# A change to a kernel

A Trainium2 kernel in raw Bass. Each change is traced through the code before it is run; then its result is given, and at the end why.

## The inputs

From the reference program:

~~~python
kernel_name = 'mk_macaron_d1_jaxref_r8_4761d8'
_drawn_inputs = setup_inputs
def setup_inputs(seed: int=0):
    np.random.seed(seed)
    _w = jnp.asarray
    def _L0_attn_setup():
        import jax, jax.numpy as jnp
        import numpy as np
        B, S, D = (2, 256, 256)
        H = 16
        HD = D // H
        key = jax.random.key(seed)
        ks = jax.random.split(key, 6)
        s = 1.0 / np.sqrt(D)
        return {'inputs': jax.random.normal(ks[0], (B, S, D), dtype=jnp.float32), 'w_q': jax.random.normal(ks[1], (D, D), dtype=jnp.float32) * s, 'w_k': jax.random.normal(ks[2], (D, D), dtype=jnp.float32) * s, 'w_v': jax.random.normal(ks[3], (D, D), dtype=jnp.float32) * s, 'w_o': jax.random.normal(ks[4], (D, D), dtype=jnp.float32) * s, 'b_o': jax.random.normal(ks[5], (D,), dtype=jnp.float32) * 0.02}
    _L0_attn_in = _L0_attn_setup()
    def _L0_ffn_setup():
        import jax, jax.numpy as jnp
        import numpy as np
        NUM_EXPERTS = 8
        TOP_K = 2
        key = jax.random.key(seed)
        ks = jax.random.split(key, 5)
        B, L, D, H = (2, 256, 256, 512)
        return {'layer_input': jax.random.normal(ks[0], (B, L, D), jnp.float32), 'router_weight': jax.random.normal(ks[1], (NUM_EXPERTS, D), jnp.float32) * 0.02, 'w_in': jax.random.normal(ks[2], (NUM_EXPERTS, 2 * H, D), jnp.float32) * 0.02, 'w_out': jax.random.normal(ks[3], (NUM_EXPERTS, D, H), jnp.float32) * 0.02, 'bias': jax.random.normal(ks[4], (D,), jnp.float32) * 0.02}
    _L0_ffn_in = _L0_ffn_setup()
    _d = {'L0_attn_inputs': _L0_attn_in['inputs'], 'L0_attn_w_q': _L0_attn_in['w_q'], 'L0_attn_w_k': _L0_attn_in['w_k'], 'L0_attn_w_v': _L0_attn_in['w_v'], 'L0_attn_w_o': _L0_attn_in['w_o'], 'L0_attn_b_o': _L0_attn_in['b_o'], 'L0_ffn_router_weight': _L0_ffn_in['router_weight'], 'L0_ffn_w_in': _L0_ffn_in['w_in'], 'L0_ffn_w_out': _L0_ffn_in['w_out'], 'L0_ffn_bias': _L0_ffn_in['bias']}
    _x0 = _d['L0_attn_inputs']
    _d['L0_attn_inputs'] = jax.random.normal(jax.random.fold_in(jax.random.key(seed), 1), (4, 256, 256), dtype=_x0.dtype)
    del _x0
    return _d
def setup_inputs(seed=0):
    import zlib
    import numpy as np
    out = dict(_drawn_inputs(seed))
    spreads = {}
    factors = {'L0_attn_b_o': 2.732,
     'L0_ffn_router_weight': 3.912,
     'L0_ffn_w_in': 3.387,
     'L0_ffn_w_out': 3.394}
    for name, (base, spread) in spreads.items():
        noise = np.random.default_rng([zlib.crc32(name.encode()), seed]).standard_normal(out[name].shape)
        drawn = base * np.exp(spread * noise) if base else spread * noise
        out[name] = jnp.asarray(drawn.astype(out[name].dtype))
    for name, factor in factors.items():
        out[name] = (out[name] * factor).astype(out[name].dtype)
    return out
~~~

## The kernel

This version passes the check below. Parts that the changes do not touch are left out, as marked.

~~~python
from contextlib import ExitStack
import numpy as np
import concourse.bass as bass
from concourse import mybir
ALU = mybir.AluOpType
ACT = mybir.ActivationFunctionType
F32 = mybir.dt.float32
F16 = mybir.dt.float16
BF16 = mybir.dt.bfloat16
I32 = mybir.dt.int32
U32 = mybir.dt.uint32
F32R = mybir.dt.float32r
AX_X = mybir.AxisListType.X
P = 128
BATCH, SEQ, D = 4, 256, 256
T = BATCH * SEQ
TILES = T // P
DK = D // P
E, TOPK, H = 8, 2, 512
HK = H // P
HEADS, HD = 16, 16
HPC = P // HD
HPAIRS = HEADS // 2
# ... lines 24 to 32 stand in the diff
SCATTERED = BLOCKS - LAST
S_EVEN, S_ODD = (SCATTERED + 1) // 2, SCATTERED // 2
ACC_BANK = (7, 5, 3, 2)
PE_ROWS = (((1, 1), (2, 1), (3, 1), (3, 0)), ((1, 1), (2, 1), (3, 1)))
DVE_ROWS = tuple(tuple((i, k) for i in range(T // P // 2) for k in range(TOPK) if (i, k) not in rows) for rows in PE_ROWS)
# ... lines 38 to 43 left out
AFTER = PEELED + 2 * LOOPED
EARLY = 3
CONSTS = 18
# ... lines 47 to 56 stand in the diff
WARM_LN = (5, 1, 0, 0)
TPAIRS = TILES // 2
EPS = 1e-5
def build(nc, x_in, wq_in, wk_in, wv_in, wo_in, bo_in, wr_in, win_in, wout_in, bias_in, out):
    with ExitStack() as ctx:
        def sb(name, shape, dt=F32):
            return ctx.enter_context(nc.sbuf_tensor(name, shape, dt))
        def sem(name):
            return ctx.enter_context(nc.semaphore(name))
        bank = [ctx.enter_context(nc.psum_tensor(f"bank{i}", [P, 512], F32)) for i in range(8)]
        gate_dram = nc.dram_tensor("gate_scratch", (TOPK * T, 1), F32, kind="Internal").ap()
        xn_dram = nc.dram_tensor("xn_scratch", (T, D), F32, kind="Internal").ap()
        y_dram = nc.dram_tensor("y_scratch", (TOPK * T + BLOCKS * P, D), F32, kind="Internal").ap()
# ... lines 70 to 72 left out
        w_lo = sb("w_lo", [P, E, DK, 2 * H], F32R)
        with ExitStack() as room:
            slot_hot = [room.enter_context(nc.sbuf_tensor(f"slot_hot{k}", [P, TILES, P], F32R)) for k in range(LAST)]
# ... lines 76 to 101 stand in the diff
            gT_lo = room_sb("gT_lo", [P, HK, P], F32R)
            wo_hi = [room_sb(f"wo_hi{u}", [P, HK, D], F32R) for u in range(2)]
            wo_lo = room_sb("wo_lo", [P, HK, D], F32R)
            gated_last = [room_sb(f"gated_last{part}", [P, D], F32R) for part in range(2)]
        with ExitStack() as room:
            gated_before = [room_sb("gated_before0", [P, D], F32R), room_sb("y_place", [P, D]),
                            room_sb("gated_before1", [P, D], F32R)]
        gated_rows = [gated_before[0::2], gated_last]
        arena = sb("arena", [P, 2 * 2 * D + 2 * H + 2 * HK * P + 3 * HK * D + 2 * D])
        def view(base, at, shape, dt=F32, names="abc"):
# ... lines 112 to 120 left out
        xn, at = view(arena, 0, [TILES, D])
        xn_late = view(arena, at, [TILES, D])[0]
        xnT, at = view(arena, at, [DK, T])
# ... lines 124 to 127 left out
        at = 0
# ... lines 129 to 131 left out
        sa, at = view(arena, at, [H])
        g, at = view(arena, at, [H])
# ... lines 134 to 140 left out
        ident_b = sb("ident_b", [P, P], BF16)
        neg_mask = sb("neg_mask", [P, P], BF16)
        before = sb("before", [P, P], F16)
# ... lines 144 to 189 left out
        neg_max = [sb(f"neg_max{u}", [P, 2, 2]) for u in range(2)]
        row_sum = placed[:, :, :, :].rearrange("p k i e -> p (k i e)")\
            .rearrange("p (b q h) -> p b q h", b=BATCH, q=2)
        inv_sum = sb("inv_sum", [P, 2, HEADS])
# ... lines 194 to 196 left out
        attn_w_loaded = sem("attn_w_loaded")
# ... lines 198 to 214 left out
        x_added = sem("x_added")
# ... lines 216 to 248 left out
        gated_lo_ready = sem("gated_lo_ready")
        spread_done = sem("spread_done")
        scattered = [sem(f"scattered{u}") for u in range(2)]
# ... lines 252 to 258 stand in the diff
        qk_ready = sem("qk_ready")
        tail_scored = sem("tail_scored")
        head_scored = sem("head_scored")
        tail_max_done = sem("tail_max_done")
        head_max_done = sem("head_max_done")
# ... lines 264 to 270 stand in the diff
        ctxT_done = sem("ctxT_done")
        ctxT_ready = sem("ctxT_ready")
        o_done = sem("o_done")
# ... lines 274 to 278 left out
        def y_bank(j):
            return 1 if isinstance(j, int) and j == BLOCKS - 1 else 6
# ... lines 281 to 286 stand in the diff
            return ap.unsqueeze(axis).to_broadcast(shape)
        x_rows = x_in.rearrange("b (j p) d -> p (b j) d", p=P)
# ... lines 289 to 293 left out
        def _(sp):
            for i in range(TPAIRS):
                rows = slice(2 * i, 2 * i + 2)
                sp.dma_start(x[:, rows, :], x_rows[:, rows, :]).then_inc(x_loaded[i], 16)
            sp.dma_start(wr[:, :, :], wr_in.rearrange("(k p) e -> p k e", p=P)).then_inc(router_loaded, 16)
            def load_w_out(e):
                sp.dma_start(w_out[:, e, :, :], wout_in[e].rearrange("(k p) n -> p k n", p=P)).then_inc(wout_loaded[e], 16)
            def pass_on_w_out():
# ... lines 302 to 307 stand in the diff
                load_w_in(e)
            load_w_out(0)
            load_w_out(1)
            load_w_in(EARLY)
            for parity in range(2):
                sp.wait_ge(gathered[parity], 16)
            load_w_out(2)
            for e in range(EARLY + 1, E):
                load_w_in(e)
                load_w_out(e - 1)
                sp.wait_ge(win_loaded[e - 1], 16)
            load_w_out(E - 1)
# ... lines 320 to 342 stand in the diff
                        if e == E // 2:
                            sp.wait_ge(gathered[0], 16 * (EVEN + 1))
                            sp.wait_ge(gathered[1], 16 * (ODD + 1))
                        load_w_out(e)
                    pass_on_w_out()
                sp.wait_ge(slots_ready, f + 1)
                sp.dma_start(gate_rows, gate[:, :, :].rearrange("p k i -> p (k i)")).then_inc(gates_stored, 16)
                sp.wait_ge(rows_zeroed, 16 * LAST * (f + 1))
                sp.wait_ge(scattered[0], 16 * S_EVEN * (f + 1))
                sp.wait_ge(scattered[1], 16 * S_ODD * (f + 1))
                for i in range(TPAIRS):
                    for k in range(TOPK):
                        sp.dma_start(y_in[:, 2 * i:2 * i + 2, k, :], y_rows[:, k, 2 * i:2 * i + 2, :])\
# ... lines 356 to 363 stand in the diff
            sp.wait_ge(out_stored, 16 * TPAIRS)
        @block.gpsimd
        def _(pool):
# ... lines 367 to 371 left out
            def iota(t, pattern, base, mult):
# ... lines 373 to 376 left out
            def inverse_root(phase, first=0, pairs=1):
                pool.wait_ge(var_ready, TPAIRS * phase + first + pairs)
                some = slice(2 * first, 2 * (first + pairs))
                pool.tensor_tensor(rstd[:, some], var_eps[:, some], minus_half[:, some], ALU.pow).then_inc(rstd_ready, pairs)
# ... lines 381 to 404 left out
            def add_bias(phase, b, first=0, pairs=TPAIRS):
                pool.wait_ge(xn_ready, TILES * phase + 2 * (first + pairs))
                rows = x[:, 2 * first:2 * (first + pairs), :]
                pool.tensor_tensor(rows, rows, bc(b[:, :], 1, [P, 2 * pairs, D]), ALU.add).then_inc(bias_added, pairs)
# ... lines 409 to 476 left out
        def _(act):
# ... lines 478 to 520 left out
            def copy_y(f, j, u, scatters_before):
# ... lines 522 to 526 left out
                act.activation(y[u][:, :], bank[6][:, 0:D], ACT.Copy).then_inc(y_copied, 1)
# ... lines 528 to 533 left out
            def ffn(f):
# ... lines 535 to 545 left out
                act.activation(e1[:, :], gap[:, :], ACT.Exp).then_inc(e1_ready, 1)
# ... lines 547 to 581 left out
            scale_rows(0)
            act.activation(e1[:, :], gap[:, :], ACT.Exp)
# ... lines 584 to 602 stand in the diff
                reach(act, probsT_done, 2 * (g - 2) + 2)
                for hh in range(2):
                    act.activation(probs[u][:, hh, 1:3, :],
                                   bank[u][:, hh * SEQ:(hh + 1) * SEQ].rearrange("p (k t) -> p k t", k=2), ACT.Exp,
                                   bias=neg_max[u][:, 1, hh:hh + 1],
                                   accum_out=row_sum[:, b, 1, head(p, hh):head(p, hh) + 1]).then_inc(tail_probs_ready, 1)
            def exp_head(g):
# ... lines 610 to 646 stand in the diff
                        copy_context((n - DIVIDE_LAG - 1) // HPAIRS)
                    if n >= QPAIRS + 1:
                        turn_out(2, (n - QPAIRS - 1,))
                turn_out(2, (TPAIRS - 2,))
                copy_context(BATCH - 1)
# ... lines 652 to 655 left out
        def _(dve):
# ... lines 657 to 663 left out
            def measure(phase, i):
# ... lines 665 to 671 left out
                dve.tensor_scalar(var_eps[:, two], mv[:, two, 1], EPS, None, ALU.add).then_inc(var_ready, 1)
            def scale(phase, i):
                to = xn_late if phase == 2 else xn
# ... lines 675 to 684 left out
            def split_low(e):
                for half in range(DK):
                    dve.wait_ge(w_hi_ready, DK * e + half + 1)
                    dve.tensor_tensor(w_lo[:, e, half, :], w_raw[:, e, half, :], w_hi[:, e, half, :].bitcast(F32),
                                      ALU.subtract).then_inc(w_lo_ready, 1)
            def route(f):
                for n, tiles in enumerate((range(TILES - 2), range(TILES - 2, TILES))):
# ... lines 692 to 700 left out
                    both = [P, TOPK, len(tiles), E]
# ... lines 702 to 705 left out
                dve.tensor_tensor(chosen[:, :, :], choice[:, 0, :, :], choice[:, 1, :, :], ALU.add).then_inc(chosen_ready, 1)
                dve.tensor_tensor(gap[:, :], best[:, :, 1], best[:, :, 0], ALU.subtract).then_inc(gap_ready, 1)
                both = [P, TOPK, TILES, E]
                pairs = "p k i e -> p (k i) e"
# ... lines 710 to 814 left out
            def settle(f, i):
# ... lines 816 to 820 left out
                dve.tensor_tensor(two, two, bank[ACC_BANK[i]][:, :], ALU.add).then_inc(x_added, 2)
            def settle_all(f):
                settle(f, 0)
                for i in range(TPAIRS):
                    if f == 0:
                        dve.wait_ge(x_added, 2 * i + 2)
# ... lines 827 to 833 left out
                    if f == 0:
# ... lines 835 to 841 left out
                        dve.tensor_scalar(var_eps[:, two], mv[:, two, 1], EPS, None, ALU.add).then_inc(var_ready, 1)
            def ffn(f):
# ... lines 844 to 850 left out
                first = expert(0)
# ... lines 852 to 879 left out
                settle_all(f)
            normalise(0)
# ... lines 882 to 893 stand in the diff
                reach(dve, tail_probs_ready, 2 * (g - 2) + 2)
                dve.tensor_reduce(neg_max[u][:, 1, :], bank[u][:, :].rearrange("p (h k) -> p h k", h=2),
                                  AX_X, ALU.max, negate=True).then_inc(tail_max_done, 1)
            def max_head(g):
# ... lines 898 to 919 stand in the diff
                rows = x[:, 2 * b:2 * b + 2, :]
                dve.tensor_tensor(rows, rows, bank[7][:, :].rearrange("p (q d) -> p q d", q=2), ALU.add)\
# ... lines 922 to 927 left out
            def sum_up(first, pairs):
                dve.wait_ge(stats_done, first + pairs)
                tiles = slice(2 * first, 2 * (first + pairs))
                for t in range(2 * first, 2 * (first + pairs)):
                    ins = dve.bn_aggr(mv[:, t, :], stats[:, t, :])
                then(ins)
# ... lines 934 to 953 stand in the diff
                        sum_up(0, BATCH - 1)
# ... lines 955 to 960 stand in the diff
            measure_batch(BATCH - 1)
            sum_up(TPAIRS - 1, 1)
            scale(2, TPAIRS - 1)
            ffn(1)
        @block.tensor
        def _(pe):
            def warm(n, into=5):
                for _ in range(n):
                    pe.matmul(bank[into][:, :], ones[:, :], bc(ones[:, :], 1, [P, 512 // P, P]), start=True, stop=True)
            def turn(phase, pairs=range(TPAIRS)):
                source = xn_late if phase == 2 else xn
                for pair in pairs:
# ... lines 973 to 975 left out
                    for k in range(DK):
                        for i in range(2):
                            at = k * 256 + i * P
                            last = pe.transpose(bank[pair % 2][:, at:at + P], source[:, 2 * pair + i, k * P:(k + 1) * P],
                                                ident[:, :])
                    last.then_inc(xnT_in_psum, 1)
            def score_experts(f, pairs):
                source = xnT_late if f else xnT
                for pair in pairs:
                    pe.wait_ge(xnT_ready, 8 * f + pair + 1)
                    for i in (2 * pair, 2 * pair + 1):
                        for k in range(DK):
                            last = pe.matmul(bank[LBANK[pair == TPAIRS - 1]][:, i * E:(i + 1) * E], source[:, k, i * P:(i + 1) * P], wr[:, k, :],
                                             start=(k == 0), stop=(k == DK - 1))
                    if pair >= TPAIRS - 2:
                        last.then_inc(logits_done, 1)
            def route(f):
# ... lines 993 to 1000 left out
                for i in range(TILES):
                    last = pe.matmul(bank[6][:, 0:E], ones[:, :], chosen[:, i, :], start=(i == 0), stop=(i == TILES - 1))
                last.then_inc(ranks_done, 1)
                warm(WARM_RANKS[f])
                pe.wait_ge(hot_ready, f + 1)
                for q in range(PAIRS):
                    last = pe.matmul(bank[7][:, 0:BLOCKS], row_hot[:, q, :], blk_pair[:, q, :], start=(q == 0),
                                     stop=(q == PAIRS - 1))
                last.then_inc(pairs_done, 1)
            def turn_block(f, j, u, gathers):
# ... lines 1011 to 1013 left out
                for k in range(DK):
                    last = pe.transpose(bank[5][:, k * P:(k + 1) * P], xb[u][:, k * P:(k + 1) * P], ident[:, :])
                last.then_inc(xT_in_psum, 1)
            def expert(j):
                return pe.value_load(block_expert[0:1, bass.ds(j, 1)], min_val=0, max_val=E - 1)
            def project(f, j, u, half, e):
# ... lines 1020 to 1025 left out
                for part, (tok, wts) in enumerate(((xT_hi, w_hi), (xT_lo, w_hi), (xT_hi, w_lo))):
# ... lines 1027 to 1032 left out
                    for k in range(DK):
                        last = pe.matmul(bank[2 * half + u][:, :], tok[u][:, k, :],
# ... lines 1035 to 1055 left out
            def spread(f, j):
# ... lines 1057 to 1060 left out
                for i in range(TPAIRS):
                    for t in (2 * i, 2 * i + 1):
                        for part, rows in enumerate(gated_rows[k]):
                            last = pe.matmul(acc(t), slot_hot[k][:, t, :], rows[:, :], start=(k == 0 and part == 0 and t % 2 == 0),
# ... lines 1065 to 1069 left out
            def add_scaled(f):
                for n, (i, k) in enumerate(PE_ROWS[f]):
                    pe.wait_ge(y_scaled, f * len(PE_ROWS[0]) + n + 1)
                    last_of = all(pair != i for pair, _ in PE_ROWS[f][n + 1:])
                    for t in (2 * i, 2 * i + 1):
                        last = pe.matmul(acc(t), ident[:, :], y_in[:, t, k, :], start=False, stop=(last_of and t % 2 == 1),
                                         skip_group_check=True)
                    if last_of:
                        last.then_inc(spread_done, 1)
            def ffn(f):
# ... lines 1080 to 1097 left out
                first = expert(0)
                project(f, 0, 0, 0, first)
                project(f, 0, 0, 1, first)
                second = expert(1)
# ... lines 1102 to 1126 left out
            pe.wait_ge(const_step, IDENT_CONSTS)
            warm(WARM_START)
            ffn(0)
# ... lines 1130 to 1136 stand in the diff
                pe.wait_ge(xnT_ready, TPAIRS + b + 1)
                if kk >= CHUNK_AHEAD and c:
# ... lines 1139 to 1144 stand in the diff
                                         start=(k == 0), stop=(k == DK - 1))
                last.then_inc(qk_done, 1)
# ... lines 1147 to 1201 stand in the diff
                if b < BATCH - 1:
                    pe.wait_ge(qk_ready, min(DK * (b + 2) + 1, CHUNKS))
                else:
                    pe.wait_ge(attn_added, b)
                for c in range(DK):
                    for qt in range(2):
                        heads = ctxv[:, qt, c * HPC:(c + 1) * HPC, :].rearrange("p h d -> p (h d)")
                        last = pe.transpose(bank[7][:, c * SEQ + qt * P:c * SEQ + (qt + 1) * P], heads, ident[:, :])
# ... lines 1210 to 1215 stand in the diff
                                         start=(c == 0), stop=(c == DK - 1))
# ... lines 1217 to 1240 stand in the diff
                        turn_context((n - DIVIDE_LAG - 1) // HPAIRS)
                    if n > DIVIDE_LAG + 1 and (n - DIVIDE_LAG - 2) % HPAIRS == 0:
                        project_out((n - DIVIDE_LAG - 2) // HPAIRS)
                    if n >= QPAIRS + 1:
                        turn(2, (n - QPAIRS - 1,))
                pe.wait_ge(attn_added, BATCH - 1)
# ... lines 1247 to 1281 left out
~~~

## The check

Each version is built for the chip and then run in the instruction-level simulator with its race detector on. The run must end, and the outputs must be finite and agree with the reference within bounds. A version can fail by a data race, a semaphore race, a deadlock, NaN or inf, wrong values, a read of memory that it has not written, or a refusal by the build. The simulator fills memory that was never written with NaN and refuses most reads of bytes that still belong to an earlier tile. The race detector takes semaphore waits and drains, with what follows from them, as order. Queue order serves between TensorE's matmuls and transposes, except in the row-tile case below; on another engine it does not order a compute instruction's write after an earlier compute instruction's read, whatever the distance. It also counts as data races, when nothing orders them, two engines on one PSUM bank and 32-partition quadrant, reads included; two matmuls from different row tiles of one tiling mode into one bank and quadrant; and two Pool instructions in which different Q7 cores both read or both write the same 16 partitions, the cores being counted from each operand's start partition. A wait on an engine's compute instruction covers its earlier compute instructions. Most reads of SBUF or PSUM bytes last written under another tensor's name are refused, padding included.

## Change 1, to the kernel above

~~~diff
--- before.py
+++ after.py
@@ -24,9 +24,9 @@
 CPAIRS = HPC // 2
 CHUNKS = BATCH * DK
 QPAIRS = BATCH * HPAIRS
-GROUP, STACK = P // 2, 3
+GROUP, STACK = P // 2, 4
 GROUP_HEADS = HPC // 2
-HEAD_KEYS = SEQ
+P_SCALE = 2.0 ** 15
 BLOCKS = (TOPK * T + E * (P - 1)) // P
 EVEN, ODD = (BLOCKS + 1) // 2, BLOCKS // 2
 LAST = 2
@@ -47,10 +47,11 @@
 IDENT_CONSTS = 3
 CHUNK_AHEAD = 5
 VBANK = (6, 4, 5, 3)
-HBANK = (2, 6)
+VTILES, VSLOTS = 6, 2
 LBANK = (3, 2)
 TURN_LAG, WEIGH_LAG = 2, 3
-DIVIDE_LAG = HPAIRS - 1 + WEIGH_LAG + 1
+LATE_VALUES = HPAIRS - 1 + WEIGH_LAG
+DIVIDE_LAG = LATE_VALUES + 1
 WARM_START, WARM_RANKS, WARM_PLAN, WARM_TURNED = 12, (11, 18), (6, 6), (4, 4)
 WARM_CONTEXT, WARM_SCORES, WARM_LAST = 4, 7, 3
 WARM_TURN = (5, 3)
@@ -76,26 +77,27 @@
         with ExitStack() as room:
             def room_sb(name, shape, dt=F32):
                 return room.enter_context(nc.sbuf_tensor(name, shape, dt))
-            v = room_sb("v", [P, TILES, HEADS, HD])
+            v = room_sb("v", [P, VTILES, HEADS, 3 * HD], BF16)
             stacks = [None] * DK
             with ExitStack() as inner_room:
                 stacks[0] = [inner_room.enter_context(nc.sbuf_tensor(f"{name}_stack0", [P, GROUP_HEADS, SEQ], F32R))
                              for name in ("q", "k")]
             xnT_late = room_sb("xnT_late", [P, DK, T])
             stacks[1] = [room_sb(f"{name}_stack1", [P, GROUP_HEADS, SEQ], F32R) for name in ("q", "k")]
-            wq, wk, wv, wo = [room_sb(name, [P, DK, D]) for name in ("wq", "wk", "wv", "wo")]
+            wq, wk, wv = [room_sb(name, [P, DK, D]) for name in ("wq", "wk", "wv")]
         w_out = sb("w_out", [P, E, HK, D])
         ctxT = wv
         xT_hi = [sb(f"xT_hi{u}", [P, DK, P], F32R) for u in range(2)]
         xT_lo = [sb(f"xT_lo{u}", [P, DK, P], F32R) for u in range(2)]
-        q_hi, q_lo = xT_hi, xT_lo
+        (q_hi, k_hi), (q_lo, k_lo) = xT_hi, xT_lo
         with ExitStack() as room:
-            pT = [room_sb(f"pT{u}", [P, 3, P]) for u in range(4)]
+            pT_hi = [room_sb(f"pT_hi{u}", [P, 3, P], F16) for u in range(4)]
+            pT_lo = [room_sb(f"pT_lo{u}", [P, 3, P], F16) for u in range(4)]
             ctxv = room_sb("ctxv", [P, 2, HEADS, HD])
             room_sb("xnT_place", [P, DK, T])
             probs = [room_sb(f"probs{u}", [P, 2, 3, P]) for u in range(2)]
-            k_hi = room_sb("k_hi", [P, DK, SEQ], F32R)
-            k_lo = room_sb("k_lo", [P, DK, SEQ], F32R)
+            wo = room_sb("wo", [P, DK, D])
+            v_rest = [room_sb(f"v_rest{u}", [P, HEADS, HD]) for u in range(VSLOTS)]
         with ExitStack() as room:
             room_sb("block_place", [P, 2 * 2 * D + 2 * H])
             gT_hi = room_sb("gT_hi", [P, HK, P], F32R)
@@ -252,7 +254,8 @@
         v_done = sem("v_done")
         v_ready = sem("v_ready")
         qk_done = sem("qk_done")
-        stacked = [[sem(f"stacked{c}{g}") for g in range(2)] for c in range(DK)]
+        stacked = [sem(f"stacked{c}") for c in range(DK)]
+        wo_loaded = sem("wo_loaded")
         qk_hi_ready = sem("qk_hi_ready")
         k_hi_ready = sem("k_hi_ready")
         k_lo_ready = sem("k_lo_ready")
@@ -264,7 +267,12 @@
         head_probs_ready = sem("head_probs_ready")
         tail_probs_ready = sem("tail_probs_ready")
         probsT_done = sem("probsT_done")
-        pT_ready = [sem(f"pT_ready{hh}") for hh in range(2)]
+        v_first_ready = sem("v_first_ready")
+        v_rest_ready = sem("v_rest_ready")
+        v_second_ready = sem("v_second_ready")
+        pT_hi_ready = [sem(f"pT_hi_ready{hh}") for hh in range(2)]
+        pT_lo_ready = sem("pT_lo_ready")
+        ctx_summed = sem("ctx_summed")
         pv_done = sem("pv_done")
         sums_inverted = sem("sums_inverted")
         ctx_ready = sem("ctx_ready")
@@ -281,6 +289,12 @@
         def reach(eng, signal, count):
             if not isinstance(count, int) or count > 0:
                 eng.wait_ge(signal, count)
+        def dve_high(g):
+            return g % 2 == 1
+        def value_place(t):
+            if t >= VTILES:
+                return bank[7][:, (t - VTILES) * D:(t - VTILES + 1) * D]
+            return bank[VBANK[t % 4]][:, 0:D]
         def head(p, hh):
             return p // CPAIRS * HPC + p % 2 * GROUP_HEADS + p % CPAIRS // 2 * 2 + hh
         def bc(ap, axis, shape):
@@ -302,6 +316,9 @@
                 for e in range(E):
                     sp.wait_ge(wout_loaded[e], 32)
                     sp.sem_inc(wout_ready)
+            def load_weights(pairs, loaded):
+                for dst, src in pairs:
+                    sp.dma_start(dst[:, :, :], src.rearrange("(k p) n -> p k n", p=P)).then_inc(loaded, 16)
             def load_w_in(e):
                 sp.dma_start(w_raw[:, e, :, :], win_in[e].rearrange("(k p) n -> p k n", p=P)).then_inc(win_loaded[e], 16)
             for e in range(EARLY):
@@ -320,23 +337,27 @@
             for dst, src in ((bias_half, bias_in), (bo, bo_in)):
                 sp.dma_start(dst[:, :], src.partition_broadcast(P)).then_inc(bias_loaded, 16)
             def stack(kk):
-                c = kk % DK
-                q_stack, k_stack = stacks[c]
+                to_q, to_k = [part[:, :, :].bitcast(F32) for part in stacks[kk % DK]]
                 sp.wait_ge(k_hi_ready, kk + 1)
+                if kk >= DK:
+                    sp.wait_ge(head_scored, CPAIRS * (kk - DK + 1))
+                for n in (0, 2):
+                    sp.dma_start(to_k[n:P:STACK, :, :], k_hi[:, :, :].bitcast(F32)).then_inc(stacked[kk % DK], 16)
+                sp.wait_ge(qk_hi_ready, kk + 1)
+                for n in (0, 1):
+                    sp.dma_start(to_q[n:P:STACK, :, :], q_hi[:, :, :].bitcast(F32)).then_inc(stacked[kk % DK], 16)
+                sp.wait_ge(k_lo_ready, kk + 1)
+                for n in (1, 3):
+                    sp.dma_start(to_k[n:P:STACK, :, :], k_lo[:, :, :].bitcast(F32)).then_inc(stacked[kk % DK], 16)
                 sp.wait_ge(qk_ready, kk + 1)
-                for g in range(2):
-                    if kk >= DK:
-                        sp.wait_ge(head_scored, (kk - DK) * CPAIRS + CPAIRS - 1 + g)
-                    rows = slice(GROUP * g, GROUP * (g + 1))
-                    for n in range(STACK):
-                        at = slice(GROUP * g + HD * n, GROUP * g + HD * (n + 1))
-                        for to, part in ((q_stack, (q_hi, q_hi, q_lo)[n][c]), (k_stack, (k_hi, k_lo, k_hi)[n][:, c, :])):
-                            if to is q_stack:
-                                part = part[:, :, :].rearrange("p q t -> p (q t)")
-                            sp.dma_start(to[at, :, :].bitcast(F32), part[rows, :].bitcast(F32)).then_inc(stacked[c][g], 16)
+                for n in (2, 3):
+                    sp.dma_start(to_q[n:P:STACK, :, :], q_lo[:, :, :].bitcast(F32)).then_inc(stacked[kk % DK], 16)
             for f in range(2):
                 if f:
-                    for kk in range(CHUNKS):
+                    stack(0)
+                    sp.wait_ge(x_added, TILES)
+                    load_weights(((wo, wo_in),), wo_loaded)
+                    for kk in range(1, CHUNKS):
                         stack(kk)
                     sp.wait_ge(logits_done, 4)
                     for e in range(E):
@@ -356,8 +377,7 @@
                             .then_inc(y_loaded[i], 16)
                 if f == 0:
                     sp.wait_ge(wo_lo_ready, BLOCKS)
-                    for dst, src in ((wq, wq_in), (wk, wk_in), (wv, wv_in), (wo, wo_in)):
-                        sp.dma_start(dst[:, :, :], src.rearrange("(k p) n -> p k n", p=P)).then_inc(attn_w_loaded, 16)
+                    load_weights(((wq, wq_in), (wk, wk_in), (wv, wv_in)), attn_w_loaded)
             for i in range(0, TILES, 2):
                 sp.wait_ge(x_added, TILES + i + 2)
                 sp.dma_start(out_rows[:, i:i + 2, :], x[:, i:i + 2, :]).then_inc(out_stored, 16)
@@ -584,19 +604,20 @@
             turn_out(1, (0,))
             act.wait_ge(x_added, TILES)
             def chunk(kk):
-                c = kk % DK
                 act.wait_ge(qk_done, kk + 1)
-                if kk >= DK:
-                    for g in range(2):
-                        act.wait_ge(stacked[c][g], 16 * 2 * STACK * (kk // DK))
-                act.activation(k_hi[:, c, :], bank[7][:, SEQ:2 * SEQ], ACT.Copy).then_inc(k_hi_ready, 1)
-                act.activation(q_hi[c][:, :, :], bank[7][:, 0:SEQ].rearrange("p (q t) -> p q t", q=2), ACT.Copy,
+                if kk:
+                    act.wait_ge(stacked[(kk - 1) % DK], 16 * 2 * STACK * ((kk - 1) // DK + 1))
+                act.activation(k_hi[:, :, :], bank[7][:, SEQ:2 * SEQ].rearrange("p (q t) -> p q t", q=2), ACT.Copy)\
+                    .then_inc(k_hi_ready, 1)
+                act.activation(q_hi[:, :, :], bank[7][:, 0:SEQ].rearrange("p (q t) -> p q t", q=2), ACT.Copy,
                                scale=1.0 / SEQ ** 0.5).then_inc(qk_hi_ready, 1)
-            def values(first, last):
-                for t in range(first, last):
-                    act.wait_ge(v_done, t + 1)
-                    act.activation(v[:, t, :, :], bank[VBANK[t % 4]][:, 0:D].rearrange("p (h d) -> p h d", h=HEADS), ACT.Copy)\
-                        .then_inc(v_ready, 1)
+            def value_first(t):
+                act.wait_ge(v_done, TILES if t >= VTILES else t + 1)
+                act.activation(v[:, t % VTILES, :, 0:HD], value_place(t).rearrange("p (h d) -> p h d", h=HEADS),
+                               ACT.Copy).then_inc(v_first_ready, 1)
+            def value_second(t):
+                act.wait_ge(v_rest_ready, t + 1)
+                act.activation(v[:, t % VTILES, :, HD:2 * HD], v_rest[t % VSLOTS][:, :, :], ACT.Copy).then_inc(v_second_ready, 1)
             def exp_tail(g):
                 b, p, u = g // HPAIRS, g % HPAIRS, g % 2
                 act.wait_ge(tail_max_done, g + 1)
@@ -610,37 +631,43 @@
                 b, p, u = g // HPAIRS, g % HPAIRS, g % 2
                 act.wait_ge(head_max_done, g + 1)
                 for hh in range(2):
-                    act.activation(probs[u][:, hh, 0, :], bank[HBANK[u]][:, hh * SEQ:hh * SEQ + P], ACT.Exp,
+                    act.activation(probs[u][:, hh, 0, :], bank[2][:, hh * P:(hh + 1) * P], ACT.Exp,
                                    bias=neg_max[u][:, 0, hh:hh + 1],
                                    accum_out=row_sum[:, b, 0, head(p, hh):head(p, hh) + 1]).then_inc(head_probs_ready, 1)
-            def copy_turned(g):
-                act.wait_ge(probsT_done, 2 * g + 2)
-                reach(act, pv_done, 2 * (g - 2) + 2)
-                act.activation(pT[g % 2 * 2 + 1][:, :, :], bank[4][:, 0:3 * P].rearrange("p (k t) -> p k t", k=3), ACT.Copy)\
-                    .then_inc(pT_ready[1], 1)
+            def high(g):
+                for hh in range(1 if dve_high(g) else 2):
+                    act.wait_ge(probsT_done, 2 * g + hh + 1)
+                    reach(act, pv_done, 2 * (g - 2) + hh + 1)
+                    act.activation(pT_hi[g % 2 * 2 + hh][:, :, :], bank[3 + hh][:, 0:3 * P].rearrange("p (k t) -> p k t", k=3),
+                                   ACT.Copy, scale=P_SCALE).then_inc(pT_hi_ready[hh], 1)
             def copy_context(b):
                 act.wait_ge(ctxT_done, b + 1)
-                act.activation(ctxT[:, :, :], bank[7][:, :].rearrange("p (k t) -> p k t", k=DK), ACT.Copy)\
+                act.activation(ctxT[:, :, :], bank[7][:, :].rearrange("p (k t) -> p k t", k=DK), ACT.Copy, scale=1.0 / P_SCALE)\
                     .then_inc(ctxT_ready, 1)
             def attend():
                 chunk(0)
-                values(0, 2)
+                value_first(0)
                 turn_out(1, (1,))
-                chunk(1)
+                value_first(1)
+                value_second(0)
                 turn_out(1, (2,))
-                values(2, 4)
+                value_second(1)
                 for n in range(QPAIRS + WEIGH_LAG):
                     if 1 <= n <= QPAIRS:
                         exp_head(n - 1)
                     if 0 <= n - TURN_LAG < QPAIRS:
-                        copy_turned(n - TURN_LAG)
+                        high(n - TURN_LAG)
                     if n < QPAIRS:
                         exp_tail(n)
                     if n == 0:
                         turn_out(1, (3,))
-                        values(4, 6)
-                    elif n == 1:
-                        values(6, 8)
+                        chunk(1)
+                    if n < 2 or n == LATE_VALUES:
+                        first = 6 if n == LATE_VALUES else 2 * n + 2
+                        for t in (first, first + 1):
+                            value_first(t)
+                        for t in (first, first + 1):
+                            value_second(t)
                     if (n + CHUNK_AHEAD) % CPAIRS == 0 and DK <= (n + CHUNK_AHEAD) // CPAIRS < CHUNKS:
                         chunk((n + CHUNK_AHEAD) // CPAIRS)
                     if n > DIVIDE_LAG and (n - DIVIDE_LAG - 1) % HPAIRS == 0:
@@ -882,12 +909,21 @@
             ffn(0)
             scale(1, TPAIRS - 1)
             def chunk(kk):
-                c = kk % DK
                 dve.wait_ge(qk_hi_ready, kk + 1)
-                dve.tensor_tensor(k_lo[:, c, :], bank[7][:, SEQ:2 * SEQ], k_hi[:, c, :].bitcast(F32), ALU.subtract)
-                dve.scalar_tensor_tensor(q_lo[c][:, :, :], bank[7][:, 0:SEQ].rearrange("p (q t) -> p q t", q=2),
-                                         1.0 / SEQ ** 0.5, q_hi[c][:, :, :].bitcast(F32),
+                dve.tensor_tensor(k_lo[:, :, :], bank[7][:, SEQ:2 * SEQ].rearrange("p (q t) -> p q t", q=2),
+                                  k_hi[:, :, :].bitcast(F32), ALU.subtract).then_inc(k_lo_ready, 1)
+                dve.scalar_tensor_tensor(q_lo[:, :, :], bank[7][:, 0:SEQ].rearrange("p (q t) -> p q t", q=2),
+                                         1.0 / SEQ ** 0.5, q_hi[:, :, :].bitcast(F32),
                                          ALU.mult, ALU.subtract).then_inc(qk_ready, 1)
+            def value_rest(t):
+                dve.wait_ge(v_first_ready, TILES if t >= VTILES else t + 1)
+                reach(dve, v_second_ready, t + 1 - VSLOTS)
+                dve.tensor_tensor(v_rest[t % VSLOTS][:, :, :], value_place(t).rearrange("p (h d) -> p h d", h=HEADS),
+                                  v[:, t % VTILES, :, 0:HD], ALU.subtract).then_inc(v_rest_ready, 1)
+            def value_third(t):
+                dve.wait_ge(v_second_ready, t + 1)
+                dve.tensor_tensor(v[:, t % VTILES, :, 2 * HD:3 * HD], v_rest[t % VSLOTS][:, :, :], v[:, t % VTILES, :, HD:2 * HD],
+                                  ALU.subtract).then_inc(v_ready, 1)
             def max_tail(g):
                 u = g % 2
                 dve.wait_ge(tail_scored, g + 1)
@@ -898,22 +934,32 @@
                 u = g % 2
                 dve.wait_ge(head_scored, g + 1)
                 reach(dve, head_probs_ready, 2 * (g - 2) + 2)
-                dve.tensor_reduce(neg_max[u][:, 0, :], bank[HBANK[u]][:, :].rearrange("p (h k) -> p h k", h=2)[:, :, 0:P],
+                dve.tensor_reduce(neg_max[u][:, 0, :], bank[2][:, 0:2 * P].rearrange("p (h k) -> p h k", h=2),
                                   AX_X, ALU.max, negate=True).then_inc(head_max_done, 1)
-            def copy_turned(g):
-                dve.wait_ge(probsT_done, 2 * g + 1)
-                reach(dve, pv_done, 2 * (g - 2) + 1)
-                dve.tensor_copy(pT[g % 2 * 2][:, :, :], bank[3][:, 0:3 * P].rearrange("p (k t) -> p k t", k=3))\
-                    .then_inc(pT_ready[0], 1)
-            def divide(b):
+            def low(g):
+                for hh in range(2):
+                    u = g % 2 * 2 + hh
+                    if hh and dve_high(g):
+                        dve.wait_ge(probsT_done, 2 * g + hh + 1)
+                        reach(dve, pv_done, 2 * (g - 2) + hh + 1)
+                        dve.tensor_scalar(pT_hi[u][:, :, :], bank[3 + hh][:, 0:3 * P].rearrange("p (k t) -> p k t", k=3),
+                                          P_SCALE, None, ALU.mult).then_inc(pT_hi_ready[hh], 1)
+                    dve.wait_ge(pT_hi_ready[hh], g + 1)
+                    dve.scalar_tensor_tensor(pT_lo[u][:, :, :], bank[3 + hh][:, 0:3 * P].rearrange("p (k t) -> p k t", k=3),
+                                             P_SCALE, pT_hi[u][:, :, :], ALU.mult, ALU.subtract).then_inc(pT_lo_ready, 1)
+            def add_up(b):
                 dve.wait_ge(pv_done, HEADS * (b + 1))
                 reach(dve, ctxT_done, b)
+                for qt in range(2):
+                    dve.tensor_reduce(ctxv[:, qt, :, :], bank[5 + qt][:, :].rearrange("p (h w d) -> p h d w", w=2, d=HD),
+                                      AX_X, ALU.add).then_inc(ctx_summed, 1)
+            def divide(b):
                 dve.reciprocal(inv_sum[:, :, :], row_sum[:, b, :, :]).then_inc(sums_inverted, 1)
                 dve.wait_ge(sums_inverted, b + 1)
-                dve.tensor_tensor(ctxv[:, :, :, :].rearrange("p q h d -> p (q h) d"),
-                                  bank[5][:, :].rearrange("p (h d) -> p h d", d=HD),
-                                  bc(inv_sum[:, :, :].rearrange("p q h -> p (q h)"), 2, [P, 2 * HEADS, HD]), ALU.mult)\
-                    .then_inc(ctx_ready, 1)
+                dve.wait_ge(ctx_summed, 2 * (b + 1))
+                heads = ctxv[:, :, :, :].rearrange("p q h d -> p (q h) d")
+                dve.tensor_tensor(heads, heads, bc(inv_sum[:, :, :].rearrange("p q h -> p (q h)"), 2, [P, 2 * HEADS, HD]),
+                                  ALU.mult).then_inc(ctx_ready, 1)
             def add_attention(b):
                 dve.wait_ge(bias_added, 2 * TPAIRS)
                 dve.wait_ge(o_done, b + 1)
@@ -934,20 +980,33 @@
                 dve.tensor_scalar(var_eps[:, tiles], mv[:, tiles, 1], EPS, None, ALU.add).then_inc(var_ready, pairs)
             def attend():
                 chunk(0)
-                chunk(1)
+                value_rest(0)
+                value_rest(1)
+                value_third(0)
+                value_third(1)
                 for n in range(QPAIRS + WEIGH_LAG):
                     if n >= DIVIDE_LAG and (n - DIVIDE_LAG) % HPAIRS == 0:
-                        divide((n - DIVIDE_LAG) // HPAIRS)
+                        add_up((n - DIVIDE_LAG) // HPAIRS)
                     if 1 <= n <= QPAIRS:
                         max_head(n - 1)
                     if n < QPAIRS:
                         max_tail(n)
+                    if n >= DIVIDE_LAG and (n - DIVIDE_LAG) % HPAIRS == 0:
+                        divide((n - DIVIDE_LAG) // HPAIRS)
                     if n > DIVIDE_LAG + 2 and (n - DIVIDE_LAG - 3) % HPAIRS == 0:
                         add_attention((n - DIVIDE_LAG - 3) // HPAIRS)
                     if 0 <= n - TURN_LAG < QPAIRS:
-                        copy_turned(n - TURN_LAG)
+                        low(n - TURN_LAG)
                     if n > DIVIDE_LAG + 3 and (n - DIVIDE_LAG - 4) % HPAIRS == 0:
                         measure_batch((n - DIVIDE_LAG - 4) // HPAIRS)
+                    if n == 0:
+                        chunk(1)
+                    if n < 2 or n == LATE_VALUES:
+                        first = 6 if n == LATE_VALUES else 2 * n + 2
+                        for t in (first, first + 1):
+                            value_rest(t)
+                        for t in (first, first + 1):
+                            value_third(t)
                     if (n + CHUNK_AHEAD) % CPAIRS == 0 and DK <= (n + CHUNK_AHEAD) // CPAIRS < CHUNKS:
                         chunk((n + CHUNK_AHEAD) // CPAIRS)
                     if n == QPAIRS:
@@ -955,6 +1014,7 @@
                     if n > QPAIRS:
                         scale(2, n - QPAIRS - 1)
                 scale(2, TPAIRS - 2)
+                add_up(BATCH - 1)
                 divide(BATCH - 1)
                 add_attention(BATCH - 1)
             attend()
@@ -1130,7 +1190,7 @@
             warm(WARM_TURN[0], 4)
             turn(1, (0,))
             warm(WARM_TURN[1], 4)
-            pe.wait_ge(attn_w_loaded, 64)
+            pe.wait_ge(attn_w_loaded, 48)
             pe.wait_ge(xnT_ready, TPAIRS + 1)
             def chunk(kk):
                 b, c = kk // DK, kk % DK
@@ -1139,6 +1199,8 @@
                     pe.wait_ge(attn_added, (kk - CHUNK_AHEAD) // DK + 1)
                 else:
                     reach(pe, qk_ready, kk)
+                    if kk == CPAIRS:
+                        pe.wait_ge(v_rest_ready, TILES)
                 for w, to in ((wq, 0), (wk, SEQ)):
                     for k in range(DK):
                         last = pe.matmul(bank[7][:, to:to + SEQ], w[:, k, c * P:(c + 1) * P], xnT[:, k, b * SEQ:(b + 1) * SEQ],
@@ -1147,55 +1209,62 @@
             def values(first, last):
                 for t in range(first, last):
                     pe.wait_ge(xnT_ready, TPAIRS + t // 2 + 1)
-                    reach(pe, v_ready, t - 3)
+                    if t < VTILES:
+                        reach(pe, v_rest_ready, t - 3)
+                    else:
+                        pe.wait_ge(qk_ready, CPAIRS)
                     for k in range(DK):
-                        last = pe.matmul(bank[VBANK[t % 4]][:, 0:D], xnT[:, k, t * P:(t + 1) * P], wv[:, k, :],
+                        last = pe.matmul(value_place(t), xnT[:, k, t * P:(t + 1) * P], wv[:, k, :],
                                          start=(k == 0), stop=(k == DK - 1))
                     last.then_inc(v_done, 1)
             def scores(tail, head):
                 jobs = []
                 if tail is not None:
-                    kk, g = tail // CPAIRS, tail % 2
-                    pe.wait_ge(stacked[kk % DK][g], 16 * 2 * STACK * (kk // DK + 1))
+                    kk = tail // CPAIRS
+                    pe.wait_ge(stacked[kk % DK], 16 * 2 * STACK * (kk // DK + 1))
                     if tail < 2:
                         pe.wait_ge(xnT_ready, TPAIRS + tail + 3)
                     reach(pe, tail_probs_ready, 2 * (tail - 2) + 2)
-                    jobs.append((tail, bank[tail % 2], 1, SEQ, tail_scored))
+                    jobs.append((tail, bank[tail % 2][:, :], 1, SEQ, tail_scored))
                 if head is not None:
-                    if head == 1:
-                        pe.wait_ge(v_ready, 5)
-                    reach(pe, head_probs_ready, 2 * (head - 2) + 2)
-                    jobs.append((head, bank[HBANK[head % 2]], 0, HEAD_KEYS, head_scored))
-                for g, to, tile, width, _ in jobs:
-                    q_stack, k_stack = stacks[g // CPAIRS % DK]
-                    rows = slice(g % 2 * GROUP, g % 2 * GROUP + STACK * HD)
-                    for hh in range(2):
+                    reach(pe, head_probs_ready, 2 * (head - 1) + 2)
+                    jobs.append((head, bank[2][:, 0:2 * P], 0, P, head_scored))
+                for hh in range(2):
+                    for g, to, tile, width, _ in jobs:
+                        q_stack, k_stack = stacks[g // CPAIRS % DK]
+                        rows = slice(g % 2 * GROUP, (g % 2 + 1) * GROUP)
                         s = g % CPAIRS // 2 * 2 + hh
-                        pe.matmul(to[:, hh * SEQ:hh * SEQ + width], q_stack[rows, s, tile * P:(tile + 1) * P],
+                        pe.matmul(to[:, hh * width:(hh + 1) * width], q_stack[rows, s, tile * P:(tile + 1) * P],
                                   k_stack[rows, s, 0:width], start=(hh == 0), stop=False, skip_group_check=True)
-                for g, to, tile, _, scored in jobs:
-                    pe.matmul(to[:, :].rearrange("p (h k) -> p h k", h=2)[:, :, tile * P:(tile + 1) * P], ident_b[:, :],
+                for g, to, tile, width, scored in jobs:
+                    pe.matmul(to.rearrange("p (h k) -> p h k", h=2)[:, :, width - P:width], ident_b[:, :],
                               bc(neg_mask[:, :], 1, [P, 2, P]), start=False, stop=True, skip_group_check=True)\
                         .then_inc(scored, 1)
             def turn_probs(g):
                 if g == 0:
-                    pe.wait_ge(v_ready, TILES)
+                    pe.wait_ge(v_rest_ready, VTILES)
                 for hh in range(2):
                     pe.wait_ge(head_probs_ready, 2 * g + hh + 1)
-                    reach(pe, pT_ready[hh], g)
+                    reach(pe, pT_lo_ready, 2 * (g - 1) + hh + 1)
                     for i in range(3):
                         last = pe.transpose(bank[3 + hh][:, i * P:(i + 1) * P], probs[g % 2][:, hh, i, :], ident[:, :])
                     last.then_inc(probsT_done, 1)
             def weigh(g):
                 b, p = g // HPAIRS, g % HPAIRS
                 if p == 0:
-                    reach(pe, ctx_ready, b)
+                    pe.wait_ge(v_ready, min(2 * b + 2, TILES))
+                    pe.wait_ge(v_rest_ready, VTILES)
+                    reach(pe, ctx_summed, 2 * b)
                 for hh in range(2):
-                    h = head(p, hh)
-                    pe.wait_ge(pT_ready[hh], g + 1)
+                    h, u = head(p, hh), g % 2 * 2 + hh
+                    pe.wait_ge(pT_lo_ready, 2 * g + hh + 1)
+                    both, second = slice(2 * HD * h, 2 * HD * (h + 1)), slice(2 * HD * h + HD, 2 * HD * (h + 1))
                     for i, (qt, kt) in enumerate(((0, 0), (1, 0), (1, 1))):
-                        last = pe.matmul(bank[5][:, qt * D + h * HD:qt * D + (h + 1) * HD], pT[g % 2 * 2 + hh][:, i, :],
-                                         v[:, 2 * b + kt, h, :], start=(kt == 0), stop=(kt == qt), skip_group_check=True)
+                        rows = v[:, (2 * b + kt) % VTILES, h, :]
+                        to = bank[5 + qt]
+                        pe.matmul(to[:, both], pT_hi[u][:, i, :], rows[:, 0:2 * HD], start=(kt == 0), stop=False)
+                        pe.matmul(to[:, second], pT_hi[u][:, i, :], rows[:, 2 * HD:3 * HD], start=False, stop=False)
+                        last = pe.matmul(to[:, both], pT_lo[u][:, i, :], rows[:, 0:2 * HD], start=False, stop=(kt == qt))
                     last.then_inc(pv_done, 1)
             def turn_context(b):
                 pe.wait_ge(ctx_ready, b + 1)
@@ -1210,6 +1279,7 @@
                 last.then_inc(ctxT_done, 1)
             def project_out(b):
                 pe.wait_ge(ctxT_ready, b + 1)
+                pe.wait_ge(wo_loaded, 16)
                 for qt in range(2):
                     for c in range(DK):
                         last = pe.matmul(bank[7][:, qt * D:(qt + 1) * D], ctxT[:, c, qt * P:(qt + 1) * P], wo[:, c, :],
@@ -1217,24 +1287,24 @@
                 last.then_inc(o_done, 1)
             def attend():
                 chunk(0)
-                values(0, 2)
+                values(0, 1)
                 turn(1, (1,))
-                chunk(1)
+                values(1, 2)
                 turn(1, (2,))
-                pe.wait_ge(x_added, TILES - 2)
-                values(2, 4)
                 pe.wait_ge(x_added, TILES)
                 for n in range(QPAIRS + WEIGH_LAG):
                     scores(n if n < QPAIRS else None, n - 1 if 1 <= n <= QPAIRS else None)
                     if n == 0:
                         turn(1, (3,))
-                        values(4, 6)
-                    elif n == 1:
-                        values(6, 8)
+                        chunk(1)
+                    if n < 2:
+                        values(2 * n + 2, 2 * n + 4)
                     if 0 <= n - TURN_LAG < QPAIRS:
                         turn_probs(n - TURN_LAG)
                     if n >= WEIGH_LAG:
                         weigh(n - WEIGH_LAG)
+                    if n == LATE_VALUES:
+                        values(VTILES, TILES)
                     if (n + CHUNK_AHEAD) % CPAIRS == 0 and DK <= (n + CHUNK_AHEAD) // CPAIRS < CHUNKS:
                         chunk((n + CHUNK_AHEAD) // CPAIRS)
                     if n > DIVIDE_LAG and (n - DIVIDE_LAG - 1) % HPAIRS == 0:
~~~

### Trace

1. Hunks in order.
- Constants: STACK 4, P_SCALE 2^15, VTILES 6, VSLOTS 2, LATE_VALUES 10, DIVIDE_LAG stays 11; HBANK removed.
- SBUF: `v` becomes BF16 [P,6,16,48]; `wo` moves rooms; q/k hi/lo alias `xT_hi`/`xT_lo`; new F16 `pT_hi`, `pT_lo`; new `v_rest`.
- Semaphores: one `stacked` per c; new `wo_loaded`, `v_first/rest/second_ready`, `pT_hi_ready`, `pT_lo_ready`, `ctx_summed`.
- Helpers: `value_place` puts tiles 6 and 7 in bank 7.
- SP: `stack` issues 8 partition-strided DMAs; `wo` loads after `x_added`.
- ACT: `chunk`, `value_first/second`, `high`; head scores read from bank 2.
- DVE: `value_rest/third`, `low`, `add_up` on banks 5 and 6.
- PE: 64-row scores, three-matmul `weigh`, late values at n=10.

2. Space. Old `v` held 8×256×4 = 8192 B and new `v` holds 6×16×48×2 = 9216 B, while that room loses `wo` (2048 B). In the other room, `pT` plus k was 6144+4096 B; now it is 6144 + 2048 (`wo`) + 2048 B. Neither room grows. `ctxv` still starts after 6144 B, and `xnT_place` still follows it. `wo` lands where `k_hi` was, loaded behind `x_added` ≥ 8, and the old `k_hi` writer also followed `act.wait_ge(x_added, TILES)`.

3. Stack layout. Does the strided destination pair the parts correctly? `to_k[n:P:4]` has 32 partitions × 1024 elements, and the source has 128 × 256. Source row r = 4j+s lands on partition 4j+n, slot s. Per j, q is hi, hi, lo, lo and k is hi, lo, hi, lo, so all four products appear over 16 values of j in a 64-row group. The old DMA mapped 64 rows onto 16 partitions × 4 slots in the same flat order, so the column order of `wq` that it assumed is kept. The Trainium skill, page "DMA: Bandwidth & Descriptors", states that the partition comes from dim 0 only; here the step of 4 sits in dim 0. Whether the builder takes that step is not shown.

4. `stacked` counts: 8 DMAs × 16 = 128 per chunk, which matches `16 * 2 * STACK`. Could kk+2's increments meet a wait meant for kk? `stack(2)` waits `head_scored` ≥ 4. Head 3 is issued at n=4, after PE passed the tail-3 wait on `stacked[0]` ≥ 128. ACT's wait on that value is in `chunk(1)`, which precedes `k_hi_ready` 3. Both waiters are past before the count moves.

5. Shared q/k buffers. ACT `chunk(kk)` waits for stack kk−1 to complete. DVE's writes of `k_lo` and `q_lo` follow `qk_hi_ready`, so they inherit that order. For a cycle: ACT `chunk(3)` at n=7 needs `stack(2)`, which needs `head_scored` 4 (PE n=4) and `qk_ready` 3 (DVE n=3). All of these come earlier. `stack(3)` needs head 7 at PE n=8, and its first user is tail 12. No cycle forms.

6. Early value banks. Tile 0 goes to bank 6, 1 to 4, 2 to 5, 3 to 3, 4 to 6, 5 to 4. `pe.wait_ge(x_added, TILES)` now precedes tiles 2 and 3. Tiles 4 and 5 wait `v_rest_ready` 1 and 2. For t=2, DVE waits `v_first_ready` 3 and reads bank 5 while ACT reads bank 3, so the banks differ. `turn_probs(0)` and `weigh(0)` wait `v_rest_ready` ≥ 6 before reusing banks 3 to 6.

7. `v_rest` slots. `value_rest(2)` overwrites slot 0, which DVE's own `value_third(0)` read. DVE order is rest0, rest1, third0, third1, then at n=0 `max_tail(0)`, `chunk(1)`, rest2. Queue order does not cover this write after read, so a wait that follows from `v_ready` or from a later DVE instruction, or an explicit drain, is needed. The waits of `value_rest(2)` are `v_first_ready` ≥ 3 and `v_second_ready` ≥ 1. `v_second_ready` 1 orders only ACT's read. An indirect route exists if someone waits on a later DVE instruction. `max_tail(0)` follows third1 and raises `tail_max_done`; ACT `exp_tail(0)` waits on it, then runs `value_first(2)`, which rest2 waits for. That chain closes rest2 and rest3.

8. For t=4 and 5 at n=1: DVE ran third2 and third3 at the end of n=0, then `max_head(0)` and `max_tail(1)`. ACT `exp_head(0)` waits `head_max_done` 1 before `value_first(4)`, so the chain holds. Tiles 6 and 7 are covered the same way by `exp_tail(10)`.

9. Late values overwrite `v` slots 0 and 1. The last reader is `weigh(7)` at n=10, issued just before `values(6, 8)`. ACT waits `v_done` 8, which covers those matmuls. DVE waits `v_first_ready` 8, so the two engines do not share bank 7 at once. Bank 7's earlier user is chunk 3 (n=7), covered by `qk_ready` ≥ 4. Its next user is chunk 4 (n=11), which waits `v_rest_ready` 8. `turn_context(0)` at n=12 waits `qk_ready` min(5,8) = 5. The last read of `wv` (n=10) precedes the `ctxT` write through `ctxT_done`.

10. Bank 2 single-buffered. Head h waits `head_probs_ready` ≥ 2h, so both exps of h−1 are done, and those followed DVE's max. The tail has parity n and the head n−1, so they use different row tiles, but they write banks 0/1 and 2. The Trainium skill, page "PSUM — Partial Sum Buffer", forbids different row tiles only within one bank. Head h+1 in the other row tile is ordered through `head_scored` and the exp chain. `start=(hh == 0)` clears the bits, hh=1 overwrites, and the mask adds at `width - P`.

11. Banks 3 and 4. Each `pT_hi_ready[hh]` gains one per g, from ACT or from DVE for odd g and hh=1. DVE's low waits g+1 after ACT's read. Could increments of `pT_hi_ready[1]` by two engines be unordered? ACT's for g=2 needs `probsT_done` 6, which needs `pT_lo_ready` 4, after DVE's wait for g=1. `pT_lo[u]` is rewritten after `pT_hi_ready`, which followed `pv_done` of g−2. Range: probabilities ≤ 1 give ≤ 32768, under the F16 maximum.

12. `weigh` accumulation. qt 0 and 1 use banks 5 and 6. Each head's group opens with `start`, and closes before the next head's `start` in that bank. `second` adds onto bits already set. The sum over w gives hi·(v1+v2+v3) + lo·(v1+v2), and `copy_context` removes the scale. The operands are F16 stationary with BF16 moving; the Trainium skill does not say whether that mix is allowed. `skip_group_check` was dropped while `second` is a subrange of the open group, and the group check is not printed.

13. `add_up(0)` at n=11 waits `pv_done` 16; `weigh(8)` waits `ctx_summed` 2 and `v_ready` 4. `divide` waits `ctx_summed` before its in-place multiply. `add_up(b)` waits `ctxT_done` b, which follows `ctx_ready`. `weigh(16)` needs `v_ready` 6 and `weigh(24)` needs 8, both reached by n=10.

14. Wait cycle at n=0: PE `chunk(1)` needs `qk_ready` 1; ACT `chunk(1)` needs `stack(0)`, which tail 0 already needed. Nothing blocks.

15. No printed line shows a certain fault. The open risks are a build refusal of the F16×BF16 matmul or the strided DMA, the group check, and aliasing in left-out lines. The riskiest access is the `v_rest` rewrite, closed through `act.wait_ge(tail_max_done, g + 1)`. The forecast is a pass.

Verdict before the run: it passes the check (chance of passing: 62 in 100).

### Result

The version passed the check. It also gave the right result on a Trainium2 chip.

## Why change 1 passed

A near version failed with a data race:

~~~text
PsumBankConflict: PSUM bank conflict (core 0): DVE READ(bank7) and the earlier Activation READ(bank7) both use PSUM bank 7, partitions 0-31, and nothing orders them: the earlier instruction is Activation instruction #150 and engine DVE is only synchronized with Activation instructions through #149.
Prior Instruction I-1178 : ACT Activation out=[dt.float32r@xT_hi0_set:[[256, 128], [1, 256]]] in=[dt.float32@bank7_set:[[512, 128], [1, 256]], 0, 0.0625, 0] func=ActivationFunctionType.Copy  update:S[qk_hi_ready]++1
[cut]
~~~

From that version to this one:

~~~diff
--- before.py
+++ after.py
@@ -613,5 +613,5 @@
                                scale=1.0 / SEQ ** 0.5).then_inc(qk_hi_ready, 1)
             def value_first(t):
-                act.wait_ge(v_done, t + 1)
+                act.wait_ge(v_done, TILES if t >= VTILES else t + 1)
                 act.activation(v[:, t % VTILES, :, 0:HD], value_place(t).rearrange("p (h d) -> p h d", h=HEADS),
                                ACT.Copy).then_inc(v_first_ready, 1)
@@ -910,13 +910,12 @@
             scale(1, TPAIRS - 1)
             def chunk(kk):
-                dve.wait_ge(k_hi_ready, kk + 1)
+                dve.wait_ge(qk_hi_ready, kk + 1)
                 dve.tensor_tensor(k_lo[:, :, :], bank[7][:, SEQ:2 * SEQ].rearrange("p (q t) -> p q t", q=2),
                                   k_hi[:, :, :].bitcast(F32), ALU.subtract).then_inc(k_lo_ready, 1)
-                dve.wait_ge(qk_hi_ready, kk + 1)
                 dve.scalar_tensor_tensor(q_lo[:, :, :], bank[7][:, 0:SEQ].rearrange("p (q t) -> p q t", q=2),
                                          1.0 / SEQ ** 0.5, q_hi[:, :, :].bitcast(F32),
                                          ALU.mult, ALU.subtract).then_inc(qk_ready, 1)
             def value_rest(t):
-                dve.wait_ge(v_first_ready, t + 1)
+                dve.wait_ge(v_first_ready, TILES if t >= VTILES else t + 1)
                 reach(dve, v_second_ready, t + 1 - VSLOTS)
                 dve.tensor_tensor(v_rest[t % VSLOTS][:, :, :], value_place(t).rearrange("p (h d) -> p h d", h=HEADS),
~~~

The tightest place is PSUM bank 7 in `chunk`. TensorE writes q into columns `0:SEQ` and k into `SEQ:2 * SEQ`. ScalarE reads k into `k_hi`, then q into `q_hi`. VectorE reads both halves again for `k_lo` and `q_lo`.

The Trainium skill, page "PSUM — Partial Sum Buffer", states that two engines on one bank and quadrant collide even when both only read and touch different columns. The check counts this as a data race.

The near version opened VectorE's `chunk` with `dve.wait_ge(k_hi_ready, kk + 1)`. That covers only ScalarE's first copy, so the `k_lo` subtract could read bank 7 while the q copy was still running. The message names that copy: I-1178 reads `bank7_set` with scale 0.0625 (1/√256) into `xT_hi0`, which is `q_hi`, and raises `qk_hi_ready`. VectorE was synchronized through #149, and the copy is #150. The VectorE read is likely the `k_lo` subtract; its line is cut.

This version waits `dve.wait_ge(qk_hi_ready, kk + 1)` before either read, which covers both ScalarE copies. The kernel before the change had the same wait.

Tiles 6 and 7 also share bank 7, and the waits `TILES if t >= VTILES else t + 1` apply the same rule to them. The near version lacked these waits too, but the message printed for it names only the `chunk` copy, so no run shows what their absence alone does. The simulator pass says nothing about the chip; the chip run gave the right result.

The trace in hindsight. Steps 5 and 9 came closest. Step 5 named VectorE's wait on `qk_hi_ready`, but only as order for the SBUF rewrite of `k_lo` and `q_lo`, not as the guard on bank 7 reads. Step 9 closed the bank 7 sharing for tiles 6 and 7. Step 15 ranked the `v_rest` rewrite as riskiest, while the near version broke on bank 7 in `chunk`.

The result settles the builder's acceptance of the F16×BF16 matmul and the partition-strided stack DMA, and that the groups without `skip_group_check` pass the check. Step 2's aliasing and step 3's column order rested on left-out lines, and the result confirms the values.

To carry over. When a change splits or moves waits around a PSUM tile that ScalarE and VectorE both read, check that the second engine's first read waits on the first engine's last read of that bank, not just on the columns it needs.
